# A change to a kernel

A Trainium2 kernel in raw Bass. Each change is traced through the code before it is run; then its result is given, and at the end why.

## The inputs

From the reference program:

~~~python
kernel_name = 'mk_xattn_seq_d4_seqx_r8_0dcd55'
~~~

The reference program's inputs, by name, type and shape:

~~~text
x: float32 [4, 256, 160]
ctx_2048: float32 [4, 256, 256]
fside_S_0: float32 [256]
L0_xattn_W_q: float32 [160, 160]
L0_xattn_W_k: float32 [256, 160]
L0_xattn_W_v: float32 [256, 160]
L0_xattn_W_k_ip: float32 [256, 160]
L0_xattn_W_v_ip: float32 [256, 160]
L0_xattn_W_out: float32 [160, 160]
L0_xattn_b_out: float32 [160]
L1_xattn_Wq: float32 [160, 160]
L1_xattn_Wk: float32 [256, 160]
L1_xattn_Wv: float32 [256, 160]
L1_xattn_Wk_ip: float32 [256, 160]
L1_xattn_Wv_ip: float32 [256, 160]
L1_xattn_Wout: float32 [160, 160]
L1_xattn_bout: float32 [160]
L2_xattn_Wq: float32 [160, 160]
L2_xattn_Wk: float32 [160, 256]
L2_xattn_Wv: float32 [160, 256]
L2_xattn_Wk_ip: float32 [160, 256]
L2_xattn_Wv_ip: float32 [160, 256]
L2_xattn_Wo: float32 [160, 160]
L2_xattn_bo: float32 [160]
L3_xattn_to_q_w: float32 [160, 160]
L3_xattn_to_k_w: float32 [256, 160]
L3_xattn_to_v_w: float32 [256, 160]
L3_xattn_to_k_object_w: float32 [256, 160]
L3_xattn_to_v_object_w: float32 [256, 160]
L3_xattn_to_k_others_w: float32 [256, 160]
L3_xattn_to_v_others_w: float32 [256, 160]
L3_xattn_to_k_ip_w: float32 [256, 160]
L3_xattn_to_v_ip_w: float32 [256, 160]
L3_xattn_to_out_w: float32 [160, 160]
L3_xattn_to_out_b: float32 [160]
~~~

## The kernel

This version passes the check below. Parts that the changes do not touch are left out, as marked.

~~~python
from contextlib import ExitStack
import concourse.bass as bass
from concourse import mybir
F32 = mybir.dt.float32
BF16 = mybir.dt.bfloat16
ACT = mybir.ActivationFunctionType
ALU = mybir.AluOpType
AX = mybir.AxisListType
P = 128
B, S, C, E, T = 4, 256, 160, 256, 256
H, D = 20, 8
NL = 4
SLOTS = NL * B
SCALE = float(D) ** -0.5
HALF = C // 2
QUADS = H // 4
NS = H // 2
NPROD = 6
ROWS = NPROD * D
QT = S // P
KT = T // P
EPS2 = 1e-24
SEGS = [
    [(0, 252), (252, 256)],
    [(0, 77), (77, 256)],
    [(0, 77), (77, 256)],
    [(0, 77), (77, 81), (81, 85), (85, 256)],
]
NTEXT = 77
PATTERN = [0, 1, 1, 2]
HROWS = [32, 32, 32, 64]
NIP0 = 4
def layer(s):
    return s // B
def batch(s):
    return s % B
def v_parts(l):
    segs = SEGS[l][:1] if l == 0 else SEGS[l]
    pairs = [(c, g) for c in range(KT) for g, (a, z) in enumerate(segs) if a < (c + 1) * P and z > c * P]
    return [pairs[i:i + 3] for i in range(0, len(pairs), 3)]
def t_rounds(l):
    units = H * HROWS[l] // P
    n = 3 if l < 3 else 4
    return [list(range(i, min(i + n, units))) for i in range(0, units, n)]
def score_quad(s, j):
    g = s * QUADS + j - 2
    return g // QUADS + 2, g % QUADS
AT_AT = {s: 8 if s < B else 12 if s == B else 6 for s in range(1, SLOTS + 1)}
def hops(s):
    at = [[] for _ in range(H)]
    ahead, next2, following, now, last = [x if 0 <= x < SLOTS else None for x in (s + 3, s + 2, s + 1, s, s - 1)]
    if last is not None:
        late = [("T", last, n, qt) for n in range(1, len(t_rounds(layer(last)))) for qt in range(QT)]
        for i, key in enumerate(late):
            at[i].append(key)
        at[AT_AT[s]].append(("AT", last))
        at[AT_AT[s] + 2].append(("OUT", last))
    if next2 is not None and layer(next2) == 1:
        at[2].append(("PT", next2))
        at[4].append(("SEM", next2))
        at[5].append(("SEMT", next2))
    if ahead is not None:
        at[3].append(("K", ahead))
        at[15 if s == B else 13].append(("Q", ahead))
        if layer(ahead) == 1:
            at[18].append(("FULL", ahead))
    if s == -1:
        at[9].append(("NORM", 0))
    if following is not None:
        for n in range(len(v_parts(layer(following)))):
            at[6 + 8 * n].append(("V", following, n))
        at[11].append(("M", following))
        if layer(following) == 0:
            at[10].append(("VIP", following, 0))
            at[12].append(("VIP", following, 1))
    if now is not None:
        at[16].append(("T", now, 0, 0))
        at[17].append(("T", now, 0, 1))
    return at
SPLIT_MAXIMA = 8
IP_NORMS, IP_ROOT, IP_LOGITS, IP_EXP, IP_WEIGHTS = 1, 3, 3, 5, 5
FIRST, LAST = -3, SLOTS
def hop_banks(s):
    return [5] if 0 <= s < B else [5, 6]
def score_banks(s):
    return [2, 3] if s < 2 * B else [2, 3, 7]
def exp_banks(s):
    return [0, 1, 7] if layer(s) == 1 else [0, 1]
class Plan:
    def __init__(self):
        self.hop, n, used = {}, 0, {5: 0, 6: 0}
        for s in range(FIRST, LAST + 1):
            for pos in hops(s):
                for key in pos:
                    bank = hop_banks(s)[n % len(hop_banks(s))]
                    self.hop[key] = (n, bank, used[bank])
                    used[bank] += 1
                    n += 1
        on6 = [(n, k, used) for k, (n, bank, used) in self.hop.items() if bank == 6]
        start = self.hop[("K", 3)][0]
        self.hops_on_6_before_text = sum(1 for n, _, _ in on6 if n < start)
        self.first_on_6_after_text = min((n, k) for n, k, _ in on6 if n > start)[1]
        self.unit, last, n = {}, {}, 0
        for a in range(SLOTS):
            for j in range(QUADS):
                for u in range(4):
                    banks = score_banks(a - 2 + (j + 2) // QUADS)
                    bank = banks[n % len(banks)]
                    self.unit[(a, j, u)] = (n, bank, last.get(bank))
                    last[bank] = n
                    n += 1
        self.st, last = {}, {}
        for n in range(SLOTS * H):
            banks = exp_banks(n // H)
            bank = banks[n % len(banks)]
            self.st[n] = (bank, last.get(bank))
            last[bank] = n
        self.st_on_7 = last[7]
        self.split, n = {}, 0
        for s in range(FIRST, LAST + 1):
            for pos in hops(s):
                for key in pos:
                    if key[0] in ("K", "Q"):
                        self.split[key] = n
                        n += 1
def program(nc, t):
    plan = Plan()
    with ExitStack() as ctx:
        def sb(name, shape, dt=F32):
            return ctx.enter_context(nc.sbuf_tensor(name, shape, dt))
        def sem(name):
            return ctx.enter_context(nc.semaphore(name))
        bank = [ctx.enter_context(nc.psum_tensor(f"bank{i}", [P, 512], F32)) for i in range(8)]
# ... lines 134 to 138 left out
        bo = sb("bo", [HALF, NL, 2])
        wk = [sb(f"wk{l}", [P, len(SEGS[l]), 2, C]) for l in range(NL)]
        wv = [sb(f"wv{l}", [P, len(SEGS[l]), 2, C]) for l in range(NL)]
        spatial = sb("spatial", [P, QT])
        segmask = sb("segmask", [P, 3, KT, 4])
# ... lines 144 to 155 left out
        probs = sb("probs", [P, 8, KT, S])
# ... lines 157 to 182 left out
        k_dram = nc.dram_tensor("k_dram", [SLOTS, 3, 2, HALF * T], BF16).ap()
        q_dram = nc.dram_tensor("q_dram", [SLOTS, 3, 2, HALF * S], BF16).ap()
        m_dram = nc.dram_tensor("m_dram", [SLOTS, 240, S], BF16).ap()
# ... lines 186 to 200 left out
        probs_ready = sem("probs_ready")
# ... lines 202 to 205 left out
        y_full = sem("y_full")
# ... lines 207 to 231 left out
        def heads_of(unit):
            return unit // 2, unit % 2
        def full_of(key):
            return plan.hop[key][0] + 1
        def hop_view(key):
            return bank[plan.hop[key][1]]
        def tr_view(l, key, units):
            r = HROWS[l]
            return hop_view(key)[:, 0:len(units) * P].rearrange("p (h r) -> p h r", r=r)
        def taken(eng, key):
            _, b, before = plan.hop[key]
            eng.wait_ge(hop_taken[b], before + 1)
        def last_values_hop(s):
            return ("V", s, len(v_parts(layer(s))) - 1)
        def st_count(s, h):
            return s * H + h + 1
        def quad_heads(j):
            return range(4 * j, 4 * j + 4)
        def k_dmas(s):
            return 8 if s < B or PATTERN[layer(s)] != PATTERN[layer(s) - 1] else 6
        def k_loaded_count(s):
            return 16 * sum(k_dmas(x) for x in range(batch(s), s + 1, B))
        @block.sync
        def _(sp):
            def load(dst, name, done):
                sp.dma_start(dst, t[name]).then_inc(done, 16)
            load(wk[0][:], "wk0", loaded_wk[0])
            sp.dma_start(ctxT[:, :, 0:T], t["ctxT"][:, :, 0:T]).then_inc(loaded_ctx[0], 16)
            load(wq[:], "wq", loaded_x)
            load(xT[:], "xT", loaded_x)
            def load_later(s):
# ... lines 263 to 272 left out
                if 0 <= s < NL - 1:
                    load(wk[s + 1][:], f"wk{s + 1}", loaded_wk[s + 1])
                    load(wv[s + 1][:], f"wv{s + 1}", loaded_w[s + 1])
            def stack(dst, src, order, done):
                for half in range(2):
                    for row, n, part, step in order:
                        a = src[part:part + (n if step else 1), half, :].rearrange("r (d x) -> r d x", d=D)
                        if not step and n > 1:
                            a = a.broadcast_to([n, D, NS * T])
                        sp.dma_start(dst[64 * half + row * D:64 * half + (row + n) * D, :], a).then_inc(done, 16)
            for s in range(FIRST, LAST):
                load_later(s)
                k = s + 3
                if k < SLOTS:
                    if k >= B:
                        sp.wait_ge(st_full, st_count(k - B, H - 1))
                    sp.wait_ge(split_ready, plan.split[("K", k)] + 1)
                    sp.dma_start(k_dram[k].rearrange("a h (p t) -> p (a h) t", p=HALF),
                                 ksplit[:].rearrange("p a h t -> p (a h) t")).then_inc(k_stored, 16)
# ... lines 292 to 317 left out
                if k < SLOTS:
                    sp.wait_ge(split_ready, plan.split[("Q", k)] + 1)
                    sp.dma_start(q_dram[k].rearrange("a h (p t) -> p (a h) t", p=HALF),
                                 qsplit[:].rearrange("p a h t -> p (a h) t")).then_inc(q_stored, 16)
# ... lines 322 to 329 left out
        def _(pe):
            mm = nc.tensor.matmul
            def begin(key):
                n, b, before = plan.hop[key]
                if before:
                    pe.wait_ge(hop_taken[b], before)
                if key == plan.first_on_6_after_text:
                    pe.wait_ge(y_free, B * H)
                return bank[b]
            def scores_for_max(a, j, u):
                qt, half = heads_of(u)
                n, b, last = plan.unit[(a, j, u)]
                if j == 0 and u == 0:
                    pe.wait_ge(k_loaded[batch(a)], k_loaded_count(a))
                    pe.wait_ge(q_loaded[batch(a)], 96 * (layer(a) + 1))
                if last is not None:
                    pe.wait_ge(s_free, last + 1)
                elif b == 7:
                    pe.wait_ge(probs_ready, plan.st_on_7 + 1)
                r0 = 64 * half
                out = bank[b]
                for i in range(2):
                    ins = mm(out[:, i * T:(i + 1) * T],
                             qstack[r0:r0 + ROWS, batch(a), 2 * j + i, qt * P:(qt + 1) * P],
                             kstack[r0:r0 + ROWS, batch(a), 2 * j + i, :],
                             start=True, stop=True)
                ins.then_inc(s_full, 1)
            def scores_for_exp(s, h):
                if h == 0:
                    pe.wait_ge(m_loaded[batch(s)], 32 * (layer(s) + 1))
                n = s * H + h
                b, last = plan.st[n]
                if last is not None:
                    pe.wait_ge(probs_ready, last + 1)
                elif b == 7:
                    pe.wait_ge(y_free, B * H)
                r0, rows = 64 * (h % 2), ROWS + 3 * len(SEGS[layer(s)])
                out = bank[b]
                for c in range(KT):
                    ins = mm(out[:, c * S:(c + 1) * S],
                             kstack[r0:r0 + rows, batch(s), h // 2, c * P:(c + 1) * P],
                             qstack[r0:r0 + rows, batch(s), h // 2, :],
                             start=True, stop=True)
                ins.then_inc(st_full, 1)
            def values_product(s, j):
                l = layer(s)
                rows, buf = HROWS[l], vals[PATTERN[l]]
                if j == 0:
                    pe.wait_ge(vals_marked, 2 if l == 3 else 1)
                    taken(pe, last_values_hop(s))
                pe.wait_ge(probs_ready, st_count(s, 4 * j + 3))
                n = s * QUADS + j
                if n:
                    pe.wait_ge(outT_ready, n)
                per = P // rows
                for g in range(4 // per):
                    for c in range(KT):
                        for i in range(per):
                            h = 4 * j + g * per + i
                            ins = mm(bank[4][i * rows:(i + 1) * rows, g * S:(g + 1) * S],
                                     buf[:, s % 2, c, h, :], probs[:, h % 8, c, :],
                                     start=(c == 0), stop=(c == 1))
                ins.then_inc(o_full, 1)
            def text_product(s, h):
                n = s * H + h
                if n >= 2:
                    pe.wait_ge(y_free, n - 1)
                elif n == 0:
                    pe.wait_ge(text_masked, 1)
                    pe.wait_ge(hop_taken[6], plan.hops_on_6_before_text)
                pe.wait_ge(probs_ready, st_count(s, h))
                out = bank[6 + n % 2]
                for qt in range(QT):
                    for c in range(KT):
                        ins = mm(out[:, qt * E:(qt + 1) * E], probs[:, h % 8, c, qt * P:(qt + 1) * P],
                                 text[:, KT * batch(s) + c, :], start=(c == 0), stop=(c == KT - 1))
                ins.then_inc(y_full, 1)
            def project(out, w, src, cols):
                for half in range(2):
                    for k in range(2):
                        ins = mm(out[0:HALF, half * cols:(half + 1) * cols], w[:, k, half * HALF:(half + 1) * HALF],
                                 src[:, k, :], start=(k == 0), stop=(k == 1))
                return ins
            def hop(key):
                kind, s = key[0], key[1]
                l, b = layer(s), batch(s)
                if kind == "NORM":
                    pe.wait_ge(ones_ready, 1)
                    pe.wait_ge(ipsq_ready, 1)
                    out = begin(key)
                    for e in range(2):
                        ins = mm(out[:, 0:B * NIP0], ones[:], ipsq[:, e].rearrange("p b n -> p (b n)"),
                                 start=(e == 0), stop=(e == 1))
                elif kind == "K":
                    if l == 0:
                        pe.wait_ge(loaded_ctx[b], 16)
                    if b == 0:
                        pe.wait_ge(loaded_wk[l], 16)
                    out = begin(key)
                    for half in range(2):
                        for g, (a, z) in enumerate(SEGS[l]):
                            for e in range(2):
                                ins = mm(out[0:HALF, half * T + a:half * T + z],
                                         wk[l][:, g, e, half * HALF:(half + 1) * HALF],
                                         ctxT[:, e, b * T + a:b * T + z], start=(e == 0), stop=(e == 1))
                elif kind == "Q":
                    if s == 0:
                        pe.wait_ge(loaded_x, 16 * 2)
                    if s >= B:
                        taken(pe, ("OUT", s - B))
                    out = begin(key)
                    ins = project(out, wq[:, l], xT[:, :, b * S:(b + 1) * S], S)
                elif kind == "M":
                    pe.wait_ge(maxsplit_ready, s + 1)
                    out = begin(key)[:].bitcast(BF16)
                    n = 3 * len(SEGS[l]) * H
                    for qt in range(QT):
                        flat = maxsplit[:, qt].rearrange("p a n -> p (a n)")
# ... lines 448 to 450 left out
                elif kind == "T":
# ... lines 452 to 456 left out
                    for i, u in enumerate(units):
                        ins = nc.tensor.transpose(out[:, i * P:(i + 1) * P], outT[:, u, qt * P:(qt + 1) * P],
                                                  ident[:])
                elif kind == "AT":
                    pe.wait_ge(attn_ready, s + 1)
                    out = begin(key)
# ... lines 463 to 470 left out
                elif kind == "V":
# ... lines 472 to 476 left out
                    for i, (c, g) in enumerate(v_parts(l)[key[2]]):
                        for e in range(2):
                            ins = mm(out[:, i * C:(i + 1) * C], ctxT[:, e, b * T + c * P:b * T + (c + 1) * P],
                                     wv[l][:, g, e, :], start=(e == 0), stop=(e == 1))
                    if l == 0:
                        for c in range(KT):
                            for e in range(2):
                                ins = mm(out[:, 2 * C + c * NIP0:2 * C + (c + 1) * NIP0],
                                         ctxT[:, e, b * T + c * P:b * T + (c + 1) * P],
                                         ctxT[:, e, (b + 1) * T - NIP0:(b + 1) * T], start=(e == 0), stop=(e == 1))
                elif kind == "VIP":
                    out = begin(key)
                    for i in range(3 if key[2] == 0 else 1):
                        col = (b + 1) * T - NIP0 + 3 * key[2] + i
                        for e in range(2):
                            ins = mm(out[:, i * C:(i + 1) * C], ctxT[:, e, col:col + 1].broadcast_to([P, P]),
                                     wv[0][:, 1, e, :], start=(e == 0), stop=(e == 1))
                elif kind == "FULL":
                    out = begin(key)
                    for e in range(2):
                        mm(out[0:NTEXT, 0:T - NTEXT], ctxT[:, e, b * T:b * T + NTEXT],
                           ctxT[:, e, b * T + NTEXT:(b + 1) * T], start=(e == 0), stop=(e == 1))
                    pe.wait_ge(full_ready, 2 * (b + 1))
                    for qt in range(QT):
                        for k in range(2):
                            ins = mm(out[:, 256 + qt * NTEXT:256 + (qt + 1) * NTEXT], qfull[:, k, qt * P:(qt + 1) * P],
                                     kfull[:, k, :], start=(k == 0), stop=(k == 1))
                elif kind == "PT":
                    pe.wait_ge(pfull_ready, b + 1)
                    out = begin(key)
                    for qt in range(QT):
                        ins = nc.tensor.transpose(out[0:NTEXT, qt * P:(qt + 1) * P], pfull[:, 1, qt, :], ident[:])
                elif kind == "SEM":
                    taken(pe, ("PT", s))
                    out = begin(key)
                    for qt in range(QT):
                        ins = mm(out[:, qt * T:(qt + 1) * T], pfullT[:, qt * P:(qt + 1) * P], textip[:],
                                 start=True, stop=True)
                elif kind == "SEMT":
                    out = begin(key)
                    for c in range(KT):
                        ins = mm(out[:, c * S:(c + 1) * S], textip[:, c * P:(c + 1) * P], pfullT[:],
                                 start=True, stop=True)
                ins.then_inc(hop_full, 1)
            for s in range(FIRST, LAST + 1):
                exp = 0 <= s < SLOTS
                for h, keys in enumerate(hops(s)):
                    j, u = divmod(h, 4)
                    a, k = score_quad(s, j)
                    if exp:
                        scores_for_exp(s, h)
                    if 0 <= a < SLOTS:
                        scores_for_max(a, k, u)
                    if exp and j:
                        if u == 1:
                            values_product(s, j - 1)
                        if layer(s) == 0:
                            text_product(s, h - 4)
                    for key in keys:
                        hop(key)
                if exp:
                    values_product(s, QUADS - 1)
                    if layer(s) == 0:
                        for h in quad_heads(QUADS - 1):
                            text_product(s, h)
        @block.scalar
        def _(act):
            def copy(out, in_, scale=None):
                if scale is None:
                    return nc.scalar.activation(out, in_, ACT.Copy)
                return nc.scalar.activation(out, in_, ACT.Copy, scale=scale)
            def exponentials(s, h):
                n = s * H + h
                if layer(s) == 1:
                    act.wait_ge(st_steered, n - B * H + 1)
                else:
                    act.wait_ge(st_full, n + 1)
                if n >= 8 and h % 4 == 0:
                    q = s * QUADS + h // 4
                    act.wait_ge(o_full, q - 1)
                    if q - 1 <= B * QUADS:
                        act.wait_ge(y_full, 4 * (q - 1))
                    elif q - 2 < B * QUADS:
                        act.wait_ge(y_full, B * H)
                nc.scalar.activation(probs[:, h % 8].rearrange("p c q -> p (c q)"), bank[plan.st[n][0]][:], ACT.Exp,
                                     scale=SCALE).then_inc(probs_ready, 1)
            def take_out(s, j):
                l = layer(s)
                n = s * QUADS + j
                per = 4 * HROWS[l] // P
                if j == 0 and s >= 1:
                    last = t_rounds(layer(s - 1))
                    act.wait_ge(hop_full, full_of(("T", s - 1, len(last) - 1, QT - 1)))
                act.wait_ge(o_full, n + 1)
                copy(outT[:, per * j:per * (j + 1), :],
                     bank[4][:, 0:per * S].rearrange("p (u q) -> p u q", u=per)).then_inc(outT_ready, 1)
            def square_norm(s, h):
                n = s * H + h
                if h == 0 and s >= 2:
                    act.wait_ge(attn_ready, s - 1)
                act.wait_ge(y_full, n + 1)
                for qt in range(QT):
                    y = bank[6 + n % 2][:, qt * E:(qt + 1) * E]
                    ins = nc.scalar.activation(y, y, ACT.Square, accum_out=norm2[:, s % 2, qt, h:h + 1])
                ins.then_inc(y_free, 1)
            def image_roots(s):
                act.wait_ge(norm_ready, s + 1)
                nc.scalar.activation(nrm[:, 3], nrm[:, 2], ACT.Sqrt).then_inc(root_ready, 1)
            def image_exponentials(s):
                act.wait_ge(fused_ready, s + 1)
                nc.scalar.activation(fused[:, 2], fused[:, 1], ACT.Exp, scale=SCALE).then_inc(fexp_ready, 1)
            def hop(key):
                kind, s = key[0], key[1]
                l, b = layer(s), batch(s)
                n, hb, _ = plan.hop[key]
                src = bank[hb]
                if kind == "NORM":
                    taken(act, key)
                    nc.scalar.activation(ipn[:, 1], ipn[:, 0], ACT.Sqrt).then_inc(root_ready, 1)
                elif kind in ("K", "Q"):
                    act.wait_ge(hop_full, n + 1)
                    dst, stored = (ksplit, k_stored) if kind == "K" else (qsplit, q_stored)
                    if s:
                        act.wait_ge(stored, 16 * s)
                    if l == 1:
                        if kind == "K":
                            if b:
                                act.wait_ge(hop_full, full_of(("FULL", s - 1)))
                            copy(kfull[:], src[0:HALF].rearrange("p (h t) -> p h t", h=2)[:, :, 0:NTEXT])\
                                .then_inc(full_ready, 1)
                        else:
                            copy(qfull[:].rearrange("p h q -> p (h q)"), src[0:HALF]).then_inc(full_ready, 1)
                    copy(dst[:, 0].rearrange("p h t -> p (h t)"), src[0:HALF]).then_inc(high_ready, 1)
                elif kind == "M":
                    act.wait_ge(hop_full, n + 1)
                    if s:
                        act.wait_ge(m_stored, 16 * s)
                    nblk = 3 * len(SEGS[l]) * H // 120
                    copy(maxT[:, 0:nblk].rearrange("p n q -> p (n q)"), src[:].bitcast(BF16)[0:120, 0:nblk * S])\
                        .then_inc(hop_taken[hb], 1)
                elif kind == "AT":
                    act.wait_ge(hop_full, n + 1)
                    copy(attnT[:].rearrange("p h q -> p (h q)"), src[0:HALF]).then_inc(hop_taken[hb], 1)
                elif kind == "V":
                    act.wait_ge(hop_full, n + 1)
                    buf = vals[PATTERN[l]]
                    if key[2] == 0:
                        act.wait_ge(vals_zeroed, 3 if l == 3 else 2)
                        if s >= 2:
                            act.wait_ge(o_full, (s - 1) * QUADS)
                    for i, (c, g) in enumerate(v_parts(l)[key[2]]):
                        ins = copy(buf[:, s % 2, c, :, 9 * g:9 * g + D],
                                   src[:, i * C:(i + 1) * C].rearrange("p (h d) -> p h d", h=H),
                                   segmask[:, PATTERN[l], c, g:g + 1])
                    if l == 0:
                        for c in range(KT):
                            ins = copy(buf[:, s % 2, c, :, 9:9 + NIP0],
                                       src[:, 2 * C + c * NIP0:2 * C + (c + 1) * NIP0].unsqueeze(1)
                                       .broadcast_to([P, H, NIP0]), segmask[:, 0, c, 0:1])
                    ins.then_inc(hop_taken[hb], 1)
                elif kind == "VIP":
                    act.wait_ge(hop_full, n + 1)
                    if s >= 2 and key[2] == 0:
                        act.wait_ge(attn_ready, s - 1)
                    m = 3 if key[2] == 0 else 1
                    copy(v_ip[:, s % 2, 3 * key[2]:3 * key[2] + m, :],
                         src[:, 0:m * C].rearrange("p (n c) -> p n c", n=m)).then_inc(hop_taken[hb], 1)
                elif kind == "FULL":
                    act.wait_ge(hop_full, n + 1)
                    if b:
                        act.wait_ge(hop_full, full_of(("SEMT", s - 1)))
                    copy(textip[:, NTEXT:T], src[0:NTEXT, 0:T - NTEXT]).then_inc(textip_ready, 1)
                    act.wait_ge(bias_ready, b + 1)
                    for qt in range(QT):
                        ins = nc.scalar.activation(pfull[:, 0, qt, :], src[:, 256 + qt * NTEXT:256 + (qt + 1) * NTEXT],
                                                   ACT.Exp, bias=fstat[:, 1, qt:qt + 1], scale=SCALE,
                                                   accum_out=fstat[:, 2, qt:qt + 1])
                    ins.then_inc(hop_taken[hb], 1)
                elif kind == "PT":
                    act.wait_ge(hop_full, n + 1)
                    copy(pfullT[:], src[0:NTEXT, 0:S]).then_inc(hop_taken[hb], 1)
                elif kind == "SEM":
                    act.wait_ge(hop_full, n + 1)
                    if b >= 2:
                        act.wait_ge(s_free, (s - 1) * 4 * QUADS)
                    copy(semq[:, s % 2], src[:], 0.5).then_inc(hop_taken[hb], 1)
                elif kind == "SEMT":
                    act.wait_ge(hop_full, n + 1)
                    if b == 3:
                        act.wait_ge(st_steered, st_count(s - 3 - B, H - 1))
                    copy(semk[:, s % 3], src[:], 0.5).then_inc(hop_taken[hb], 1)
            for s in range(FIRST, LAST + 1):
                exp = 0 <= s < SLOTS
                if s == -1:
                    act.wait_ge(loaded_const, 16 * 6)
                for h, keys in enumerate(hops(s)):
                    j, u = divmod(h, 4)
                    if exp:
                        exponentials(s, h)
                        if j:
                            if u == 1:
                                take_out(s, j - 1)
                            if layer(s) == 0:
                                square_norm(s, h - 4)
                    if h == IP_ROOT and s >= 1 and layer(s - 1) == 0:
                        image_roots(s - 1)
                    if h == IP_EXP and s >= 1 and layer(s - 1) == 0:
                        image_exponentials(s - 1)
                    for key in keys:
                        hop(key)
                if exp:
                    take_out(s, QUADS - 1)
                    if layer(s) == 0:
                        for h in quad_heads(QUADS - 1):
                            square_norm(s, h)
        @block.vector
        def _(dve):
            steps = [0]
            def link(ins):
                steps[0] += 1
                ins.then_inc(dve_step, 1)
                dve.wait_ge(dve_step, steps[0])
            tt, ts, stt = nc.vector.tensor_tensor, nc.vector.tensor_scalar, nc.vector.scalar_tensor_tensor
            def maxima(a, j, u):
                qt, half = heads_of(u)
                n, b, _ = plan.unit[(a, j, u)]
                l = layer(a)
                if j == 0 and u == 0 and a >= 2:
                    dve.wait_ge(maxsplit_ready, a - 1)
                dve.wait_ge(s_full, n + 1)
                src = bank[b][:].rearrange("p (s t) -> p s t", s=2)
                dst = negmax[:, a % 2, qt, 0:len(SEGS[l]) * H]\
                    .rearrange("p (g e s) -> p s g e", g=len(SEGS[l]), e=2)[:, 2 * j:2 * j + 2, :, half]
                if l == 1 and j == 0 and u == 0:
                    taken(dve, ("SEM", a))
                def take(g, z):
                    lo, hi = SEGS[l][g][0], SEGS[l][z - 1][1]
                    return nc.vector.tensor_reduce(
                        dst[:, :, g:z], src[:, :, lo:hi].rearrange("p s (g k) -> p s g k", g=z - g),
                        AX.X, ALU.max, negate=True)
# ... lines 717 to 731 left out
            def steer(s, h):
                n = s * H + h
                if h == 0:
                    taken(dve, ("SEMT", s))
                dve.wait_ge(st_full, n + 1)
                scores = bank[plan.st[n][0]][:]
                tt(scores, scores, semk[:, s % 3], ALU.add).then_inc(st_steered, 1)
            def wide(x):
                return x.unsqueeze(3).broadcast_to([P, QT, H, NIP0])
            def image_norms(s):
                dve.wait_ge(y_free, (s + 1) * H)
                link(tt(nrm[:, 0], norm2[:, s % 2], rsum[:, :, :, 0], ALU.mult))
                link(tt(nrm[:, 1], nrm[:, 0], rsum[:, :, :, 0], ALU.mult))
                nc.vector.tensor_scalar_max(nrm[:, 2], nrm[:, 1], EPS2).then_inc(norm_ready, 1)
            def image_logits(s):
                flat = fused[:].rearrange("p i q h n -> p i (q h) n")
                line = fused[:].rearrange("p i q h n -> p i (q h n)")
                dve.wait_ge(root_ready, s + 2)
                link(nc.vector.reciprocal(nrm[:, 0], nrm[:, 3]))
                link(tt(fused[:, 0], dots[:], wide(nrm[:, 0]), ALU.mult))
                link(tt(flat[:, 1], flat[:, 0], ipn[:, 2, batch(s)].unsqueeze(1).broadcast_to([P, QT * H, NIP0]),
                        ALU.mult))
                link(stt(line[:, 0], line[:, 1], 0.5 / SCALE,
                         s_ip[:, batch(s)].rearrange("p q h n -> p (q h n)"), ALU.mult, ALU.add))
                link(nc.vector.tensor_reduce(fsum[:, 0], fused[:, 0], AX.X, ALU.max))
                tt(fused[:, 1], fused[:, 0], wide(fsum[:, 0]), ALU.subtract).then_inc(fused_ready, 1)
            def image_weights(s):
                dve.wait_ge(fexp_ready, s + 1)
                link(nc.vector.tensor_reduce(fsum[:, 0], fused[:, 2], AX.X, ALU.add))
                link(nc.vector.reciprocal(fsum[:, 1], fsum[:, 0]))
                link(tt(fsum[:, 2], fsum[:, 1], spatial[:].unsqueeze(2).broadcast_to([P, QT, H]), ALU.mult))
                tt(fused[:, 0], fused[:, 2], wide(fsum[:, 2]), ALU.mult).then_inc(weights_ready, 1)
            def hop(key):
# ... lines 765 to 784 left out
                elif kind == "T":
# ... lines 786 to 792 left out
                    if rnd == 0 and qt == 0 and s:
                        dve.wait_ge(hop_full, full_of(("AT", s - 1)))
                    if l == 0:
                        link(nc.vector.reciprocal(rsum[:, qt, h0:h1, 0], view[:, :, D]))
# ... lines 797 to 822 left out
                elif kind == "FULL":
                    dve.wait_ge(textip_ready, b + 1)
                    link(nc.vector.tensor_reduce(fstat[:, 0], src[:, 256:256 + QT * NTEXT]
                                                 .rearrange("p (q t) -> p q t", q=QT), AX.X, ALU.max, negate=True))
                    ts(fstat[:, 1], fstat[:, 0], SCALE, None, ALU.mult).then_inc(bias_ready, 1)
                    taken(dve, key)
                    link(nc.vector.reciprocal(fstat[:, 3], fstat[:, 2]))
# ... lines 830 to 833 left out
            def mark_segments(zeroed, patterns):
                dve.wait_ge(vals_zeroed, zeroed)
                for pattern, segs in patterns:
                    for c in range(KT):
                        for g in range(segs):
                            ins = ts(vals[pattern][:, :, c, :, 9 * g + D],
                                     ones[:, 0:2 * H].rearrange("p (i h) -> p i h", i=2),
                                     segmask[:, pattern, c, g:g + 1], None, ALU.mult)
                ins.then_inc(vals_marked, 1)
# ... lines 843 to 848 left out
            for s in range(FIRST, LAST + 1):
# ... lines 850 to 853 left out
                if s == 0:
                    dve.wait_ge(loaded_text, 16)
                    odd = text[:].rearrange("p (b c) e -> p c b e", c=KT)[:, 1]
                    ts(odd, odd, segmask[:, 0, 1, 0:1], None, ALU.mult).then_inc(text_masked, 1)
                for h, keys in enumerate(at):
                    j, u = divmod(h, 4)
                    a, k = score_quad(s, j)
                    if 0 <= s < SLOTS and layer(s) == 1:
                        steer(s, h)
                    if 0 <= a < SLOTS:
                        maxima(a, k, u)
                    for key in keys:
                        hop(key)
                    if s >= 1 and layer(s - 1) == 0:
                        for step, done in ((IP_NORMS, image_norms), (IP_LOGITS, image_logits),
                                           (IP_WEIGHTS, image_weights)):
                            if h == step:
                                done(s - 1)
                if s == 7:
                    mark_segments(3, ((2, 4),))
        @block.gpsimd
        def _(pool):
            steps = [0]
            def link(ins):
                steps[0] += 1
                ins.then_inc(pool_step, 1)
                pool.wait_ge(pool_step, steps[0])
# ... lines 881 to 884 left out
            def lower_parts(key):
                kind, s = key[0], key[1]
                i = plan.split[key]
                pool.wait_ge(rest_ready, i + 1)
                parts = (ksplit if kind == "K" else qsplit)[:].rearrange("p a h t -> p a (h t)")
                nc.gpsimd.tensor_tensor(parts[:, 2], rest[:], parts[:, 1], ALU.subtract).then_inc(split_ready, 1)
            tt = nc.gpsimd.tensor_tensor
            def image_sum(s):
                pool.wait_ge(weights_ready, s + 1)
                taken(pool, ("VIP", s, 1))
                for qt in range(QT):
                    link(tt(ipprod[:].rearrange("p n (h d) -> p n h d", h=H),
                            v_ip[:, s % 2].rearrange("p n (h d) -> p n h d", h=H),
                            fused[:, 0, qt].rearrange("p h n -> p n h").unsqueeze(3).broadcast_to([P, NIP0, H, D]),
                            ALU.mult))
                    link(tt(ipprod[:, 0:2], ipprod[:, 0:2], ipprod[:, 2:4], ALU.add))
                    link(tt(ipprod[:, 0], ipprod[:, 0], ipprod[:, 1], ALU.add))
                    ins = tt(attn[:, qt], ipprod[:, 0], attn[:, qt], ALU.add)
                    if qt < QT - 1:
                        link(ins)
                ins.then_inc(attn_ready, 1)
            def split_maxima(a):
                n = len(SEGS[layer(a)]) * H
                pool.wait_ge(s_free, (a + 1) * 4 * QUADS)
                if a:
                    pool.wait_ge(hop_full, full_of(("M", a - 1)))
                src, left = negmax[:, a % 2, :, 0:n], maxrest[:, :, 0:n]
                flat = maxsplit[:].rearrange("p q a n -> p q (a n)")
                part = [flat[:, :, p * n:(p + 1) * n] for p in range(3)]
                link(nc.gpsimd.tensor_copy(part[0], src))
                link(nc.gpsimd.tensor_tensor(left, src, part[0], ALU.subtract))
                link(nc.gpsimd.tensor_copy(part[1], left))
                nc.gpsimd.tensor_tensor(part[2], left, part[1], ALU.subtract).then_inc(maxsplit_ready, 1)
            for s in range(FIRST, LAST + 1):
                image = s >= 1 and layer(s - 1) == 0
                for h, keys in enumerate(hops(s)):
                    for key in keys:
                        if key in plan.split:
                            lower_parts(key)
                    if image and h == IP_WEIGHTS:
                        image_sum(s - 1)
                    if h == SPLIT_MAXIMA and 0 <= s + 1 < SLOTS:
                        split_maxima(s + 1)
                if s == 6:
                    pool.wait_ge(o_full, B * QUADS)
                    nc.gpsimd.memset(vals_wide[:], 0.0).then_inc(vals_zeroed, 1)
def kernel(**inputs):
    import ml_dtypes
    import numpy as np
    import concourse.bacc as bacc
    from concourse.bass_utils import run_bass_kernel_spmd as run
    f = lambda name: np.asarray(inputs[name])
    def by_half(w):
        return w.reshape(w.shape[0], NS, 2, D).transpose(0, 2, 3, 1).reshape(w.shape[0], C)
    def rows(w):
        n = HALF if w.shape[0] == C else P
        return w.reshape(-1, n, w.shape[1]).transpose(1, 0, 2)
    names = [
        dict(q="L0_xattn_W_q", k=["L0_xattn_W_k", "L0_xattn_W_k_ip"], v=["L0_xattn_W_v", "L0_xattn_W_v_ip"],
             o="L0_xattn_W_out", b="L0_xattn_b_out"),
        dict(q="L1_xattn_Wq", k=["L1_xattn_Wk", "L1_xattn_Wk_ip"], v=["L1_xattn_Wv", "L1_xattn_Wv_ip"],
             o="L1_xattn_Wout", b="L1_xattn_bout"),
        dict(q="L2_xattn_Wq", k=["L2_xattn_Wk", "L2_xattn_Wk_ip"], v=["L2_xattn_Wv", "L2_xattn_Wv_ip"],
             o="L2_xattn_Wo", b="L2_xattn_bo"),
        dict(q="L3_xattn_to_q_w", k=[f"L3_xattn_to_k_{x}w" for x in ("", "object_", "others_", "ip_")],
             v=[f"L3_xattn_to_v_{x}w" for x in ("", "object_", "others_", "ip_")],
             o="L3_xattn_to_out_w", b="L3_xattn_to_out_b"),
    ]
    w = lambda l, name: f(name).T if l == 2 else f(name)
    arrays = {
        "xT": f("x").reshape(B * S, 2, HALF).transpose(2, 1, 0),
# ... lines 956 to 966 left out
    for l in (0, 1, 3):
        marks = np.zeros((len(SEGS[l]), T), np.float32)
        for g, (a, z) in enumerate(SEGS[l]):
            marks[g, a:z] = 1
            masks[:, PATTERN[l], :, g] = marks[g].reshape(KT, P).T
        arrays[f"marks{PATTERN[l]}"] = np.tile(marks, (3, NS)).astype(ml_dtypes.bfloat16)
# ... lines 973 to 977 left out
    t = {k[3:]: nc.dram_tensor(k, a.shape, mybir.dt.from_np(a.dtype), kind="ExternalInput").ap()
         for k, a in arrays.items()}
    t["out"] = nc.dram_tensor("out", (HALF, 2, B * S), F32, kind="ExternalOutput").ap()
    program(nc, t)
    r = run(nc, [arrays], core_ids=[0])
    return r.results[0]["out"].transpose(2, 1, 0).reshape(B, S, C)
~~~

## The check

Each version is built for the chip and then run in the instruction-level simulator with its race detector on. The run must end, and the outputs must be finite and agree with the reference within bounds. A version can fail by a data race, a semaphore race, a deadlock, NaN or inf, wrong values, a read of memory that it has not written, or a refusal by the build. The simulator fills memory that was never written with NaN and refuses most reads of bytes that still belong to an earlier tile.

## Change 1, to the kernel above

~~~diff
--- before.py
+++ after.py
@@ -45,40 +45,46 @@
 def score_quad(s, j):
     g = s * QUADS + j - 2
     return g // QUADS + 2, g % QUADS
-AT_AT = {s: 8 if s < B else 12 if s == B else 6 for s in range(1, SLOTS + 1)}
+def behind(s, h):
+    if h >= 4:
+        return (s, h - 4) if 0 <= s < SLOTS else None
+    return (s - 1, H + h - 4) if s >= 1 and s - 1 not in (B - 1, SLOTS - 1) else None
 def hops(s):
     at = [[] for _ in range(H)]
     ahead, next2, following, now, last = [x if 0 <= x < SLOTS else None for x in (s + 3, s + 2, s + 1, s, s - 1)]
+    def put(pos, *key):
+        at[pos].append(key)
+    if next2 is not None and layer(next2) == 1:
+        put(0, "PT", next2)
+        put(5, "SEM", next2)
+        put(6, "SEMT", next2)
     if last is not None:
         late = [("T", last, n, qt) for n in range(1, len(t_rounds(layer(last)))) for qt in range(QT)]
         for i, key in enumerate(late):
-            at[i].append(key)
-        at[AT_AT[s]].append(("AT", last))
-        at[AT_AT[s] + 2].append(("OUT", last))
-    if next2 is not None and layer(next2) == 1:
-        at[2].append(("PT", next2))
-        at[4].append(("SEM", next2))
-        at[5].append(("SEMT", next2))
+            put(3 + i, *key)
+        pos = (11 if s < B else 12) if layer(last) == 0 else 4 + len(late)
+        put(pos, "AT", last)
+        put(pos + 2, "OUT", last)
     if ahead is not None:
-        at[3].append(("K", ahead))
-        at[15 if s == B else 13].append(("Q", ahead))
+        put(1, "K", ahead)
+        put(15, "Q", ahead)
         if layer(ahead) == 1:
-            at[18].append(("FULL", ahead))
+            put(18, "FULL", ahead)
     if s == -1:
-        at[9].append(("NORM", 0))
+        put(9, "NORM", 0)
     if following is not None:
         for n in range(len(v_parts(layer(following)))):
-            at[6 + 8 * n].append(("V", following, n))
-        at[11].append(("M", following))
+            put(7 + 7 * n, "V", following, n)
+        put(10, "M", following)
         if layer(following) == 0:
-            at[10].append(("VIP", following, 0))
-            at[12].append(("VIP", following, 1))
+            put(12, "VIP", following, 0)
+            put(14, "VIP", following, 1)
     if now is not None:
-        at[16].append(("T", now, 0, 0))
-        at[17].append(("T", now, 0, 1))
+        put(16, "T", now, 0, 0)
+        put(17, "T", now, 0, 1)
     return at
 SPLIT_MAXIMA = 8
-IP_NORMS, IP_ROOT, IP_LOGITS, IP_EXP, IP_WEIGHTS = 1, 3, 3, 5, 5
+IP_NORMS, IP_ROOT, IP_LOGITS, IP_EXP, IP_WEIGHTS = 4, 6, 6, 8, 8
 FIRST, LAST = -3, SLOTS
 def hop_banks(s):
     return [5] if 0 <= s < B else [5, 6]
@@ -387,7 +393,7 @@
                         for i in range(per):
                             h = 4 * j + g * per + i
                             ins = mm(bank[4][i * rows:(i + 1) * rows, g * S:(g + 1) * S],
-                                     buf[:, s % 2, c, h, :], probs[:, h % 8, c, :],
+                                     buf[:, s % 2, c, h, :], probs[:, (s * H + h) % 8, c, :],
                                      start=(c == 0), stop=(c == 1))
                 ins.then_inc(o_full, 1)
             def text_product(s, h):
@@ -401,7 +407,7 @@
                 out = bank[6 + n % 2]
                 for qt in range(QT):
                     for c in range(KT):
-                        ins = mm(out[:, qt * E:(qt + 1) * E], probs[:, h % 8, c, qt * P:(qt + 1) * P],
+                        ins = mm(out[:, qt * E:(qt + 1) * E], probs[:, n % 8, c, qt * P:(qt + 1) * P],
                                  text[:, KT * batch(s) + c, :], start=(c == 0), stop=(c == KT - 1))
                 ins.then_inc(y_full, 1)
             def project(out, w, src, cols):
@@ -527,14 +533,15 @@
                         scores_for_exp(s, h)
                     if 0 <= a < SLOTS:
                         scores_for_max(a, k, u)
-                    if exp and j:
+                    done = behind(s, h)
+                    if done:
                         if u == 1:
-                            values_product(s, j - 1)
-                        if layer(s) == 0:
-                            text_product(s, h - 4)
+                            values_product(done[0], done[1] // 4)
+                        if layer(done[0]) == 0:
+                            text_product(*done)
                     for key in keys:
                         hop(key)
-                if exp:
+                if s in (B - 1, SLOTS - 1):
                     values_product(s, QUADS - 1)
                     if layer(s) == 0:
                         for h in quad_heads(QUADS - 1):
@@ -558,7 +565,7 @@
                         act.wait_ge(y_full, 4 * (q - 1))
                     elif q - 2 < B * QUADS:
                         act.wait_ge(y_full, B * H)
-                nc.scalar.activation(probs[:, h % 8].rearrange("p c q -> p (c q)"), bank[plan.st[n][0]][:], ACT.Exp,
+                nc.scalar.activation(probs[:, n % 8].rearrange("p c q -> p (c q)"), bank[plan.st[n][0]][:], ACT.Exp,
                                      scale=SCALE).then_inc(probs_ready, 1)
             def take_out(s, j):
                 l = layer(s)
@@ -670,21 +677,22 @@
                 if s == -1:
                     act.wait_ge(loaded_const, 16 * 6)
                 for h, keys in enumerate(hops(s)):
-                    j, u = divmod(h, 4)
+                    u = h % 4
                     if exp:
                         exponentials(s, h)
-                        if j:
-                            if u == 1:
-                                take_out(s, j - 1)
-                            if layer(s) == 0:
-                                square_norm(s, h - 4)
+                    done = behind(s, h)
+                    if done:
+                        if u == 1:
+                            take_out(done[0], done[1] // 4)
+                        if layer(done[0]) == 0:
+                            square_norm(*done)
                     if h == IP_ROOT and s >= 1 and layer(s - 1) == 0:
                         image_roots(s - 1)
                     if h == IP_EXP and s >= 1 and layer(s - 1) == 0:
                         image_exponentials(s - 1)
                     for key in keys:
                         hop(key)
-                if exp:
+                if s in (B - 1, SLOTS - 1):
                     take_out(s, QUADS - 1)
                     if layer(s) == 0:
                         for h in quad_heads(QUADS - 1):
@@ -921,10 +929,10 @@
                     for key in keys:
                         if key in plan.split:
                             lower_parts(key)
+                    if h == SPLIT_MAXIMA and 0 <= s + 1 < SLOTS:
+                        split_maxima(s + 1)
                     if image and h == IP_WEIGHTS:
                         image_sum(s - 1)
-                    if h == SPLIT_MAXIMA and 0 <= s + 1 < SLOTS:
-                        split_maxima(s + 1)
                 if s == 6:
                     pool.wait_ge(o_full, B * QUADS)
                     nc.gpsimd.memset(vals_wide[:], 0.0).then_inc(vals_zeroed, 1)
~~~

### Trace

1. Hunks in order.
 - `hops`: PT 2→0, SEM 4→5, SEMT 5→6, K 3→1, Q 13→15 (15 at `s == B` already), late T 0+i→3+i, V 6+8n→7+7n, M 11→10, VIP 10/12→12/14. AT becomes 11 (s<4), 12 (s=4), else 4+len(late), with OUT two later. IP steps move 1,3,3,5,5→4,6,6,8,8. Banks 5/6, `hop_full` and `hop_taken` are touched.
 - `values_product`, `text_product`, `exponentials`: the `probs` slot changes from h%8 to n%8.
 - PE and ACT loops: `behind` moves the last quad of a step to h=0..3 of the next, except after s=3 and s=15.
 - Pool: `split_maxima` before `image_sum` at h=8.

2. Does a `probs` write hit a slot still being read? H=20, so head n goes to n%8 in the writer and both readers (`(s * H + h) % 8`, `n % 8`). At h%4==0 the wait is `o_full >= q-1`, which covers quads 0..q-2. The new writes replace heads n-8..n-5, exactly quad q-2. At s=1,h=0: n=20, slots 4..7, old heads 12..15, quad 3; q=5 gives `o_full >= 4` and `y_full >= 16`. At h=4: n=24, slots 0..3, old heads 16..19; `o_full >= 5`, `y_full >= 20`. At s=4,h=4: q=21, 80 text products. At q=22 the replaced quad 20 has no text product. Both readers are covered.

3. Are those counts reachable? PE issues `values_product(s-1,4)` at (s,1) and text heads 16..19 at (s,0..3), all before h=4. ACT at (s,0) needs quad 5s-2, issued at (s-1,17). Text n needs `y_free >= n-1`, met by `square_norm(s-1,16..19)` at ACT (s,0..3). `scores_for_exp` at (s,4) needs only exponentials of (s,2), or of (s,1) with three banks. No cycle.

4. `behind` at its edges. (4,0..3) and (16,0..3) give None, and `if s in (B - 1, SLOTS - 1)` issues quad 4 in place. (0,0..3) gives None. (16,h>=4) gives None. Each quad is issued once, in order, on both engines. Bank 4: quad n waits `outT_ready >= n`, with `take_out(s-1,4)` at ACT (s,1) before `values_product(s,0)` at (s,5).

5. `take_out(s,0)` at ACT (s,5) waits for the last T of s-1. For layers 0..2 that is position 4. For s=13..15 layer 3 has 10 units, three rounds, late T at 3,4,5,6, so ACT at h=5 waits for PE at h=6. Is that a loop? PE at h=5 needs probs of head 3 and `outT_ready` 5s, both given by then. At h=6 `scores_for_exp` needs exponentials of h=4, `scores_for_max` needs DVE maxima. `begin` for T at 5 and 6 needs earlier hops taken; T belongs to DVE's `hop`, whose wait lines are partly left out, and the printed ones ask nothing later of ACT. The late T's have no ACT-taken hop between them. PE reaches the hop and ACT is released.

6. Are late T inputs present? The T waits are left out, but `take_out(s-1,4)` is at ACT (s,1), ahead of position 3. T(now,0,0) at 16 uses units 0..2, whose last copy is at ACT (s,13).

7. Image chain. `image_norms(s-1)` at DVE h=4 waits `y_free >= 20s`, which ACT reaches at (s,3). Hops run before it at h=4, so T(s-1,1,1) has written `rsum`, through `link`. ACT roots at h=6 need that. DVE logits at h=6 need the root; at s=4 `steer(4,6)` precedes them, so ACT's exponential at h=6 is fed. ACT exp at h=8 needs logits, DVE weights at h=8 need exp. For s=1..3 ACT (s,8) needs text(s,4) from PE (s,8), whose `scores_for_max` needs the h=6 unit, already reduced, and K/Q loads of a=s+2 split at driver s-1. Pool sums then; AT waits at PE 11 or 12, OUT at 13 or 14, Q at 15 after `taken(OUT)`. Order holds.

8. Reuse in that chain: `norm2[s%2]` is rewritten by `square_norm(s,0)` at (s,4), waiting `attn_ready >= s-1`, the sum of s-2 at driver s-1. `v_ip` is rewritten by VIP at 12, waiting `attn_ready` from pool h=8. `attn` and `rsum` are rewritten by T(s,0,0) at 16 after DVE waits for AT(s-1). That also orders pool's `fused` reads before the next logits.

9. Pool order: `split_maxima(s+1)` needs `s_free >= (s+2)*20`; `score_quad` finishes a=s+1 at h=7. It also needs M(s), at driver s-1. M at 10 needs `maxsplit_ready` s+2, given at pool h=8 without waiting for `image_sum`. At DVE (s,8) `maxima(s+2)` needs the split of s, done at driver s-1.

10. Layer 1 preparation. PT at (s,0) waits `pfull_ready`, from FULL at DVE (s-1,18); ACT's FULL part is at the same step, so nobody needs PE past (s,0). K at 1 overwrites `kfull` only after `full_of(("FULL", s - 1))`, again h=18 of the previous driver. FULL at 18 waits for both K and Q copies, Q at 15. `textip` is guarded by SEMT of the previous key, at 6 of the same driver. `pfullT` is rewritten by PT after ACT's FULL passed that same wait. SEM at 5 precedes its first reader, maxima at h=8. Key 7's `semk[1]` waits for `st_steered >= 20`, reached in driver 4 before driver 5, position 6.

11. Bank plan. `start = self.hop[("K", 3)][0]`: is K(3) still the first hop of s=0? Position 1, nothing at 0 (next2=2 is layer 0), so yes. Bank 6 hops before it all lie in s<0. Text 0 waits for them; the first bank 6 hop after text waits `y_free >= 80`, met at the end of s=3. Exp n=80 goes to 80%3=2, bank 7, with the same wait. The maxima on bank 7 from s=8 wait `st_on_7`.

12. Vals: V at 7 for key s+1 waits `o_full >= 5s`, reached by `values_product(s-1,4)` at PE (s,1). Layer 3 has two parts, at 7 and 14, both before (s+1,5). The pool memset at s=6 waits 20 quads, all done by s=3.

13. K/Q stores: the K store waits `st_full` of (k-4,19), PE's previous driver. ACT's next split waits `16 * s` stores. K still precedes M and Q within a driver, the order SP stores in; the SP middle lines are left out and not judged.

14. Weighing: no failure was found. The riskiest accesses are the deferred last quad with n%8 slots, closed by `act.wait_ge(o_full, q - 1)` and its `y_full` pair, and the forward wait of step 5, closed by PE needing nothing from ACT beyond h=5. The remaining risk lies in the omitted DVE and SP waits. The forecast is a pass.

Verdict before the run: it passes the check (chance of passing: 82 in 100).

### Result

The version passed the check.

## Why change 1 passed

A near version failed with a data race:

~~~text
RaceCondition: Single-core race (core 0)
WRITE(probs) without proper synchronization with prior op READ(probs) which is PE instruction #337, but this WRITE is only synchronized with PE instructions through #334.
Prior Instruction I-976 :  PE Matmult wait:S[probs_ready]>=17 out=[dt.float32@bank6_set:[[512, 128], [1, 256]]] in=[dt.float32@text_set:[[2048, 128], [1, 256]], dt.float32@probs_set:[[4096, 128], [1, 128]]] start_tensor_calc=True stop_tensor_calc=False tile_size=(128, 128) tile_position=(0, 0) 
[cut]
~~~

From that version to this one:

~~~diff
--- before.py
+++ after.py
@@ -394,5 +394,5 @@
                             h = 4 * j + g * per + i
                             ins = mm(bank[4][i * rows:(i + 1) * rows, g * S:(g + 1) * S],
-                                     buf[:, s % 2, c, h, :], probs[:, h % 8, c, :],
+                                     buf[:, s % 2, c, h, :], probs[:, (s * H + h) % 8, c, :],
                                      start=(c == 0), stop=(c == 1))
                 ins.then_inc(o_full, 1)
@@ -408,5 +408,5 @@
                 for qt in range(QT):
                     for c in range(KT):
-                        ins = mm(out[:, qt * E:(qt + 1) * E], probs[:, h % 8, c, qt * P:(qt + 1) * P],
+                        ins = mm(out[:, qt * E:(qt + 1) * E], probs[:, n % 8, c, qt * P:(qt + 1) * P],
                                  text[:, KT * batch(s) + c, :], start=(c == 0), stop=(c == KT - 1))
                 ins.then_inc(y_full, 1)
@@ -566,5 +566,5 @@
                     elif q - 2 < B * QUADS:
                         act.wait_ge(y_full, B * H)
-                nc.scalar.activation(probs[:, h % 8].rearrange("p c q -> p (c q)"), bank[plan.st[n][0]][:], ACT.Exp,
+                nc.scalar.activation(probs[:, n % 8].rearrange("p c q -> p (c q)"), bank[plan.st[n][0]][:], ACT.Exp,
                                      scale=SCALE).then_inc(probs_ready, 1)
             def take_out(s, j):
~~~

The fragile place is the deferred last quad. `behind` now puts heads 16..19 of step 0 at h=0..3 of step 1, after `exponentials(1, 0)` on ACT. That call has n=20, q=5 and waits `o_full >= 4` and `y_full >= 16`: quads 0..3 and text products 0..15.

With `n % 8` it writes slot 4, last held by n=12, so both waits cover its readers. H=20 is not a multiple of 8. The near version's `h % 8` sends the write to slot 0, which holds n=16. The message's PE Matmult with `wait:S[probs_ready]>=17` and output on `bank6_set` fits `text_product(0, 16)`, whose completion is `y_full` 17, one beyond the wait. `values_product(0, 4)` would read that slot later still.

The old kernel also used `h % 8`. There ACT ran `take_out(0, 4)` and `square_norm(0, 16..19)` at the end of step 0, waiting `o_full >= 5` and `y_full` up to 20 before the next exponential.

The deciding rule comes from the code: the wait releases the quad two back, so the slot index must advance continuously across steps unless the consumer counts waited for cover the old readers of the slot it returns to. The checker's message confirms it.

On a chip. No chip run of this version is shown, and a pass in the simulator leaves that open.

The trace in hindsight. The forecast was right. Step 2 decided it: n=20 takes slots 4..7, whose old heads 12..15 lie within `o_full >= 4` and `y_full >= 16`.

Step 3 is false at s=4: "`values_product(s-1,4)` at (s,1)"; step 12 repeats it. `behind(4, 1)` is None and that quad runs at the end of step 3, as step 4 says. The same exception is missed where step 3 puts text heads 16..19 and `square_norm(s-1,16..19)` at (s,0..3), where steps 4 and 6 put `take_out(s-1,4)` at ACT (s,1), and where step 7 has `y_free >= 20s` reached at (s,3): at s=4 all of these come at the end of step 3. Step 6's "uses units 0..2" is false for layer 3, whose round 0 has units 0..3, last copied at (s,9). No conclusion changes.

Steps 5, 6, 8, 10 and 13 lean on left-out PE, DVE or SP lines. The pass settles, for the simulator, the doubts about DVE and SP waits that step 14 kept open.

To carry over. When consumers are deferred past a step boundary, recompute which ring slot the first writes of the next step hit, and check that the consumer counts waited for cover that slot's old readers. A per-step index breaks if the step length is not a multiple of the ring size and the consumer counts waited for do not cover the old readers of the slot it returns to.
